# A change to a kernel

A Trainium2 kernel in Tile for eight cores. Each change is traced through the code before it is run; then its result is given, and at the end why.

## The inputs

From the reference program:

~~~python
kernel_name = 'mk_prb_d1_jaxref_r4_4adf6a'
~~~

The reference program's inputs, by name, type and shape, before any split over the cores:

~~~text
L0_attn_x: bfloat16 [1, 2048, 512]
L0_attn_x_q: bfloat16 [1, 1, 512]
L0_attn_x_k: bfloat16 [1, 1, 512]
L0_attn_x_v: bfloat16 [1, 1, 512]
L0_attn_Wq: bfloat16 [512, 512]
L0_attn_Wk: bfloat16 [512, 512]
L0_attn_Wv: bfloat16 [512, 512]
L0_attn_emb0: bfloat16 [1, 1, 512]
L0_attn_emb1: bfloat16 [1, 1, 512]
L0_ffn_Wr: bfloat16 [64, 512]
L0_ffn_router_bias: bfloat16 [64]
L0_ffn_affinity: bfloat16 [64, 4]
L0_ffn_te_W1: bfloat16 [256, 512]
L0_ffn_te_b1: bfloat16 [256]
L0_ffn_te_W2: bfloat16 [4, 256]
L0_ffn_te_b2: bfloat16 [4]
L0_ffn_Wg: bfloat16 [64, 512, 128]
L0_ffn_Wu: bfloat16 [64, 512, 128]
L0_ffn_Wd: bfloat16 [64, 128, 512]
L0_ffn_Sg: bfloat16 [2, 512, 512]
L0_ffn_Su: bfloat16 [2, 512, 512]
L0_ffn_Sd: bfloat16 [2, 512, 512]
~~~

## The kernel

This version passes the check below.

~~~python
import numpy as np
import ml_dtypes
import concourse.bass as bass
from concourse import mybir
from concourse.kernels.custom_comms.mesh import (
    tile_mesh_allgather_device,
    tile_mesh_alltoall_device,
)
BF = mybir.dt.bfloat16
F32 = mybir.dt.float32
I32 = mybir.dt.int32
U32 = mybir.dt.uint32
ALU = mybir.AluOpType
ACTF = mybir.ActivationFunctionType
AX = mybir.AxisListType
ALL = [list(range(8))]
NT = 18
CAP = 288
NX = NT - 8
T = 2048
TH = 0.001
def input_shard_spec():
    return {"L0_attn_x": (None, ("core_a", "core_b", "hbm"), None)}
def kernel(tc, ins, outs):
    nc = tc.nc
    x = ins["L0_attn_x"]
    out = outs[0]
    pid = nc.sync.partition_id()
    p_ = np.arange(128)
    e_ = np.arange(64)
    rows = lambda a: np.tile(np.asarray(a, dtype=np.float64)[None, :], (128, 1))
    neg = np.where(p_[None, :] >= p_[:, None], 0.0, -30000.0)
    parts_b = [
        ("ident", np.eye(128)), ("ones", np.ones((128, 128))),
        ("ustr", (p_[:, None] < p_[None, :]).astype(np.float64)), ("neg", neg),
        ("iota128", rows(p_)),
        ("rm64", rows(np.arange(128) % 64 != 0)), ("rm8", rows(e_ % 8 != 0)),
    ]
    parts_f = [
        ("b1c", rows((e_ // 8) * 64 * 128 + (e_ % 8) * 128)), ("iotahi", rows((np.arange(8)[:, None] * 64 + np.arange(NT)[None, :]).reshape(-1))), ("dconst", rows((7 - e_ % 8) * 128)),
        ("tl1", np.concatenate([p_[:, None] + 1 + 128 * i for i in range(2) for j in range(4)], 1)),
        ("src256", rows(np.arange(8) * 256)), ("iotx", rows(np.arange(NX))),
        ("ones", np.ones((128, 128))),
    ]
    def build(parts, dt):
        off, o = {}, 0
        for n, a in parts:
            off[n] = (o, a.shape[1])
            o += a.shape[1]
        return off, np.concatenate([a for _, a in parts], 1).astype(dt)
    offb, cb = build(parts_b, ml_dtypes.bfloat16)
    offf, cf = build(parts_f, np.float32)
    cb_d = nc.inline_tensor(cb, name="cst_b")
    cf_d = nc.inline_tensor(cf, name="cst_f")
    before_d = nc.inline_tensor(np.repeat((np.arange(8)[None, :] < np.arange(8)[:, None]).astype(np.float64), 128, axis=1).astype(ml_dtypes.bfloat16), name="cst_before")
    own_d = nc.inline_tensor(np.concatenate([np.eye(8), np.eye(8, k=-1)], 1).astype(np.float32), name="cst_own")
    xn_own_d = nc.dram_tensor("xn_own_d", [256, 512], BF)
    ret_d = nc.dram_tensor("ret_d", [8 * CAP, 512], BF)
    xn_all_d = ret_d[0:T, :]
    rcv_d = nc.dram_tensor("rcv_d", [8 * CAP + 128, 512], BF)
    from contextlib import ExitStack
    with ExitStack() as st:
        cst = st.enter_context(tc.tile_pool(name="cst", bufs=1))
        wk = st.enter_context(tc.tile_pool(name="wk", bufs=2))
        ps = st.enter_context(tc.tile_pool(name="ps", bufs=1, space=bass.MemoryType.PSUM))
        def ps1(tag, shape, dt=F32):
            return ps.tile(list(shape), dt, tag=tag, bufs=2 if tag in "Sg" else 1, name="ps" + tag)
        def psS(shape=(128, 512), dt=F32):
            return ps1("S", shape, dt)
        turn = [0]
        def psR(shape=(128, 512), dt=F32):
            turn[0] += 1
            return ps1("Sg"[turn[0] % 2], shape, dt)
        ET = mybir.EngineType
        with tc.manual_schedule():
            def after(dma, ev):
                tc.add_manual_dep(getattr(dma, "ins", dma), getattr(ev, "ins", ev).name, mybir.DependencyInfo(mybir.DependencyClass.Sync, mybir.DependencyReason.DATA), reason="keep the DMA rings short")
            cbt = cst.tile(list(cb.shape), BF, name="cbt")
            cft = cst.tile(list(cf.shape), F32, name="cft")
            B = lambda n: cbt[:, offb[n][0]:offb[n][0] + offb[n][1]]
            C = lambda n: cft[:, offf[n][0]:offf[n][0] + offf[n][1]]
            xo = cst.tile([128, 2, 512], BF, name="xo")
            Wr_n = cst.tile([64, 512], BF, name="Wr_n")
            te1_n = cst.tile([128, 2, 512], BF, name="te1_n")
            te2_n = cst.tile([4, 256], BF, name="te2_n")
            aff = cst.tile([128, 64, 4], BF, name="aff")
            b1 = cst.tile([128, 2], BF, name="b1")
            b2 = cst.tile([128, 4], BF, name="b2")
            rb = cst.tile([128, 64], BF, name="rb")
            bef = cst.tile([1, 1024], BF, name="bef")
            ownm = cst.tile([128, 16], F32, name="ownm")
            mix = cst.tile([128, 3, 4], BF, name="mix")
            wn = {c: cst.tile([128, 4, 512], BF, name="wn" + c) for c in "qkv"}
            def load_wn(c):
                return nc.sync.dma_start(out=wn[c][:], in_=ins["L0_attn_W" + c][:, :].rearrange("(o p) d -> p o d", p=128))
            nc.sync.dma_start(out=xo[:], in_=x[0].rearrange("(i p) d -> p i d", p=128))
            nc.scalar.dma_start(out=cbt[:], in_=cb_d[:, :])
            nc.sync.dma_start(out=Wr_n[:], in_=ins["L0_ffn_Wr"][:, :])
            nc.scalar.dma_start(out=te1_n[:], in_=ins["L0_ffn_te_W1"][:, :].rearrange("(o p) d -> p o d", p=128))
            nc.sync.dma_start(out=te2_n[:], in_=ins["L0_ffn_te_W2"][:, :])
            nc.scalar.dma_start(out=cft[:], in_=cf_d[:, :])
            for ci, c in enumerate("qkv"):
                nc.sync.dma_start(out=mix[:, ci, :], in_=ins["L0_attn_x_" + c][0, 0, :].rearrange("(k p) -> p k", p=128))
            nc.scalar.dma_start(out=b1[:], in_=ins["L0_ffn_te_b1"][:].rearrange("(o p) -> p o", p=128))
            nc.scalar.dma_start(out=b2[:], in_=ins["L0_ffn_te_b2"][:].partition_broadcast(128))
            nc.scalar.dma_start(out=rb[:], in_=ins["L0_ffn_router_bias"][:].partition_broadcast(128))
            load_wn("q")
            kbt = cst.tile([65, T], BF, name="kbt")
            qb = cst.tile([65, T], BF, name="qb")
            va = cst.tile([128, 16, 65], BF, name="va")
            zero = cst.tile([128, 512], BF, name="zero")
            nc.gpsimd.memset(zero[:], 0.0)
            nc.gpsimd.memset(kbt[64:65, :], 1.0)
            nc.gpsimd.memset(qb[64:65, :], 0.0)
            nc.gpsimd.memset(va[:, :, 64:65], 1.0)
            identb = B("ident")
            warm = cst.tile([1, 2], F32, name="warm")
            nc.gpsimd.memset(warm[:], 0.0)
            nc.scalar.activation(warm[:, 0:1], warm[:, 0:1], ACTF.Gelu)
            bs = cst.tile([128, 2, 6], F32, name="bs")
            mv = cst.tile([128, 2, 2], F32, name="mv")
            for i in range(2):
                nc.vector.bn_stats(bs[:, i, :], xo[:, i, :])
            for i in range(2):
                nc.vector.bn_aggr(mv[:, i, :], bs[:, i, :])
            rs = cst.tile([128, 2], F32, name="rs")
            ve = cst.tile([128, 2], F32, name="ve")
            nc.vector.tensor_scalar(ve[:], mv[:, :, 1], 1e-5, None, op0=ALU.add)
            mh = cst.tile([128, 2], F32, name="mh")
            nc.gpsimd.memset(mh[:], -0.5)
            nc.gpsimd.tensor_tensor(rs[:], ve[:], mh[:], op=ALU.pow)
            xn = cst.tile([128, 2, 512], BF, name="xn")
            for i in range(2):
                nc.vector.tensor_scalar(xn[:, i, :], xo[:, i, :], mv[:, i, 0:1], rs[:, i:i + 1], op0=ALU.subtract, op1=ALU.mult)
            xT = cst.tile([128, 4, 256], BF, name="xT")
            pt = ps1("t", [128, 4, 256], BF)
            for k in range(4):
                for i in range(2):
                    nc.tensor.transpose(pt[:, k, i * 128:(i + 1) * 128], xo[:, i, k * 128:(k + 1) * 128], identb)
            nc.scalar.copy(xT[:], pt[:])
            pw = ps1("o", [128, 4, 64], BF)
            for k in range(4):
                nc.tensor.transpose(pw[:, k, :], Wr_n[:, k * 128:(k + 1) * 128], identb[0:64, 0:64])
            WrT = cst.tile([128, 4, 64], BF, name="WrT")
            nc.vector.tensor_copy(WrT[:], pw[:])
            te1T = cst.tile([128, 4, 256], BF, name="te1T")
            pt3 = psS((128, 4, 256), BF)
            for k in range(4):
                for o in range(2):
                    nc.tensor.transpose(pt3[:, k, o * 128:(o + 1) * 128], te1_n[:, o, k * 128:(k + 1) * 128], identb)
            nc.scalar.copy(te1T[:], pt3[:])
            pt4 = ps1("y", [128, 2, 4], BF)
            for o in range(2):
                nc.tensor.transpose(pt4[:, o, :], te2_n[:, o * 128:(o + 1) * 128], identb[0:4, 0:4])
            te2T = cst.tile([128, 2, 4], F32, name="te2T")
            nc.vector.tensor_copy(te2T[:], pt4[:])
            pm = ps1("y", [128, 8])
            for k in range(4):
                for i in range(2):
                    nc.tensor.matmul(pm[:, k:k + 1], xn[:, i, k * 128:(k + 1) * 128], B("ones")[:, 0:1], start=(i == 0), stop=(i == 1))
            for k in range(4):
                nc.tensor.matmul(pm[:, 4 + k:5 + k], xn[:, 1, k * 128:(k + 1) * 128], identb[:, 127:128], start=True, stop=True)
            xms = cst.tile([128, 8], F32, name="xms")
            ev_xms = nc.vector.tensor_copy(xms[:], pm[:])
            xma = cst.tile([128, 8, 8], F32, name="xma")
            tile_mesh_allgather_device(tc, xma[:], xms[:], "R p k -> S p R k", replica_groups=ALL)
            nc.sync.dma_start(out=xn_own_d[:, :].rearrange("(i p) d -> p i d", p=128), in_=xn[:])
            after(load_wn("k"), ev_xms)
            nc.sync.dma_start(out=ownm[:], in_=own_d[bass.ds(pid, 1), :].partition_broadcast(128))
            nc.sync.dma_start(out=aff[:].rearrange("p e n -> p (e n)"), in_=ins["L0_ffn_affinity"][:, :].rearrange("e n -> (e n)").partition_broadcast(128))
            nc.sync.dma_start(out=bef[:], in_=before_d[bass.ds(pid, 1), :])
            emb = cst.tile([128, 2, 512], BF, name="emb")
            embh = cst.tile([128, 2, 64], BF, name="embh")
            for i in range(2):
                nc.sync.dma_start(out=emb[:, i, :], in_=ins[f"L0_attn_emb{i}"][0, 0, :].partition_broadcast(128))
                nc.sync.dma_start(out=embh[:, i, :], in_=ins[f"L0_attn_emb{i}"][0, 0, bass.ds(pid * 64, 64)].partition_broadcast(128))
            nc.sync.dma_start(out=rcv_d[8 * CAP:8 * CAP + 128, :], in_=zero[:])
            nc.sync.dma_start(out=ret_d[T:8 * CAP, :].rearrange("(n p) d -> p n d", p=128), in_=zero[:].unsqueeze(1).to_broadcast([128, 8 * CAP // 128 - 16, 512]))
            WgS = cst.tile([128, 2, 8, 4, 128], BF, name="WgS")
            WdS = cst.tile([128, 8, 512], BF, name="WdS")
            Sgu = cst.tile([128, 2, 2, 4, 512], BF, name="Sgu", tag="big0")
            Sg, Su = Sgu[:, 0], Sgu[:, 1]
            Sd = cst.tile([128, 2, 4, 512], BF, name="Sd")
            def load_w(w, h):
                nmn = ("Wg", "Wu")[w]
                return nc.sync.dma_start(out=WgS[:, w, h * 4:h * 4 + 4].rearrange("p e k f -> p e (k f)"), in_=ins["L0_ffn_" + nmn][bass.ds(pid * 8 + h * 4, 4), :, :].rearrange("e (p k) f -> p e (k f)", k=4))
            def load_d(h):
                return nc.sync.dma_start(out=WdS[:, h * 4:h * 4 + 4], in_=ins["L0_ffn_Wd"][bass.ds(pid * 8 + h * 4, 4), :, :].rearrange("e f d -> f e d"))
            def load_s(tl, nmn, i):
                return nc.sync.dma_start(out=tl[:, i], in_=ins["L0_ffn_" + nmn][i].rearrange("(k p) d -> p k d", p=128))
            tile_mesh_allgather_device(tc, xn_all_d, xn_own_d[:, :], replica_groups=ALL)
            xnT = cst.tile([128, 4, 257], BF, name="xnT")
            pt2 = psR((128, 4, 256), BF)
            for k in range(4):
                for i in range(2):
                    nc.tensor.transpose(pt2[:, k, i * 128:(i + 1) * 128], xn[:, i, k * 128:(k + 1) * 128], identb)
            nc.scalar.copy(xnT[:, :, 1:257], pt2[:])
            mixf = cst.tile([128, 3, 4], F32, name="mixf")
            nc.vector.tensor_copy(mixf[:], mix[:])
            D = cst.tile([128, 4, 256], BF, name="D")
            inT = cst.tile([128, 3, 4, 256], BF, name="inT")
            def mixin(ci):
                for k in range(4):
                    nc.scalar.activation(inT[:, ci, k, :], D[:, k, :], ACTF.Copy, scale=mixf[:, ci, k:k + 1])
            def mixadd(ci):
                nc.vector.tensor_add(inT[:, ci, :, :], inT[:, ci, :, :], xnT[:, :, 1:257])
            wT = {c: cst.tile([128, 4, 512], BF, name=f"wT{c}") for c in "qkv"}
            def wtrans(c):
                for h in range(2):
                    ptw = psR((128, 2, 512), BF)
                    for k in range(2):
                        for o in range(4):
                            nc.tensor.transpose(ptw[:, k, o * 128:(o + 1) * 128], wn[c][:, o, (2 * h + k) * 128:(2 * h + k + 1) * 128], identb)
                    nc.scalar.copy(wT[c][:, 2 * h:2 * h + 2, :], ptw[:])
            pr = ps1("o", [128, 3, 64])
            for k in range(4):
                nc.tensor.matmul(pr[:, 2, :], B("ones"), WrT[:, k, :], start=(k == 0), stop=(k == 3))
            for i in range(2):
                for k in range(4):
                    nc.tensor.matmul(pr[:, i, :], xT[:, k, i * 128:(i + 1) * 128], WrT[:, k, :], start=(k == 0), stop=(k == 3))
            cs = cst.tile([128, 64], F32, name="cs")
            nc.vector.tensor_copy(cs[:], pr[:, 2, :])
            Lraw = cst.tile([128, 2, 64], F32, name="Lraw")
            nm = cst.tile([128, 2], F32, name="nm")
            nc.vector.tensor_scalar(nm[:], mv[:, :, 0], -1.0, None, op0=ALU.mult)
            for i in range(2):
                tmp = wk.tile([128, 64], F32, name="tmpl")
                nc.vector.scalar_tensor_tensor(tmp[:], cs[:], nm[:, i:i + 1], pr[:, i, :], op0=ALU.mult, op1=ALU.add)
                nc.vector.tensor_scalar(Lraw[:, i, :], tmp[:], rs[:, i:i + 1], None, op0=ALU.mult)
            LBr = cst.tile([128, 2, 64], F32, name="LBr")
            bc2 = lambda ap: ap.unsqueeze(1).to_broadcast([128, 2, 64])
            nc.vector.tensor_tensor(LBr[:], Lraw[:], bc2(rb[:]), op=ALU.add)
            wtrans("q")
            xmT = cst.tile([128, 4], F32, name="xmT")
            nc.vector.tensor_reduce(out=xmT[:], in_=xma[:, :, 0:4].rearrange("p r k -> p k r"), axis=AX.X, op=ALU.add)
            xmh = cst.tile([128, 2, 4], BF, name="xmh")
            nc.vector.tensor_copy(xmh[:, 0, :], xmT[:])
            nc.vector.tensor_sub(xmh[:, 1, :], xmT[:], xmh[:, 0, :])
            prv = cst.tile([128, 4, 8], F32, name="prv")
            nc.vector.tensor_tensor(prv[:], xma[:, :, 4:8].rearrange("p r k -> p k r"), ownm[:, 8:16].unsqueeze(1).to_broadcast([128, 4, 8]), op=ALU.mult)
            with nc.allow_low_precision("one nonzero term"):
                nc.vector.tensor_reduce(out=xnT[:, :, 0], in_=prv[:], axis=AX.X, op=ALU.add)
            nc.vector.tensor_sub(D[:], xnT[:, :, 0:256], xnT[:, :, 1:257])
            ph = ps1("t", [128, 2])
            for o in range(2):
                for k in range(4):
                    for w in range(2):
                        nc.tensor.matmul(ph[:, o:o + 1], te1T[:, k, o * 128:(o + 1) * 128], xmh[:, w, k:k + 1], start=(k == 0 and w == 0), stop=(k == 3 and w == 1))
            h1 = cst.tile([128, 2, 128], F32, name="h1")
            for o in range(2):
                nc.scalar.activation(h1[:, o, :], ph[:, o:o + 1].to_broadcast([128, 128]), ACTF.Gelu, bias=b1[:, o:o + 1], scale=1.0 / T)
            pz = ps1("t", [128, 4])
            for o in range(2):
                nc.tensor.matmul(pz[:], h1[:, o, :], te2T[:, o, :], start=(o == 0), stop=(o == 1))
            nc.scalar.activation(warm[:, 1:2], warm[:, 1:2], ACTF.Exp)
            z = cst.tile([128, 4], F32, name="z")
            ev_z = nc.vector.tensor_add(z[:], pz[:], b2[:])
            zm = cst.tile([128, 4], F32, name="zm")
            nc.vector.tensor_reduce(out=zm[:, 0:1], in_=z[:], axis=AX.X, op=ALU.max, negate=True)
            nc.scalar.activation(z[:], z[:], ACTF.Exp, bias=zm[:, 0:1], accum_out=zm[:, 1:2])
            mixin(0)
            mixin(1)
            nc.vector.reciprocal(zm[:, 2:3], zm[:, 1:2])
            nc.vector.tensor_scalar(z[:], z[:], zm[:, 2:3], 0.5, op0=ALU.mult, op1=ALU.mult)
            dom = cst.tile([128, 64], F32, name="dom")
            nc.vector.tensor_scalar(dom[:], aff[:, :, 0], z[:, 0:1], None, op0=ALU.mult)
            for n in range(1, 4):
                nc.vector.scalar_tensor_tensor(dom[:], aff[:, :, n], z[:, n:n + 1], dom[:], op0=ALU.mult, op1=ALU.add)
            qks = cst.tile([128, 8, 256], BF, name="qks")
            qks4 = qks[:].rearrange("p (m two) t -> p two m t", two=2)
            def qk(ci, c, hs=None):
                for h in (range(2) if hs is None else hs):
                    pq = psR((128, 2, 256))
                    for m in range(2):
                        for k in range(4):
                            nc.tensor.matmul(pq[:, m, :], wT[c][:, k, (2 * h + m) * 128:(2 * h + m + 1) * 128], inT[:, ci, k, :], start=(k == 0), stop=(k == 3))
                    for two in range(2):
                        nc.scalar.copy(qks4[ci * 64:(ci + 1) * 64, two, 2 * h:2 * h + 2], pq[two * 64:(two + 1) * 64])
            LB = cst.tile([128, 2, 64], F32, name="LB")
            nc.vector.tensor_tensor(LB[:], LBr[:], bc2(dom[:]), op=ALU.add)
            v8 = cst.tile([128, 2, 8], F32, name="v8")
            rep = cst.tile([128, 2, 64], F32, name="rep")
            for i in range(2):
                nc.vector.max(v8[:, i, :], LB[:, i, :])
            nc.vector.memset(v8[:, :, 4:8], 3.0e38)
            for i in range(2):
                nc.vector.match_replace(out=rep[:, i, :], in_to_replace=v8[:, i, :], in_values=LB[:, i, :], imm_value=-3.0e38)
            M = cst.tile([128, 2, 64], BF, name="M")
            nc.vector.tensor_tensor(M[:], LB[:], rep[:], op=ALU.is_gt)
            pk = ps1("y", [128, 3, 64])
            for i in range(2):
                nc.tensor.matmul(pk[:, 0, :], B("ones"), M[:, i, :], start=(i == 0), stop=(i == 1))
            cown = cst.tile([1, 64], BF, name="cown")
            nc.scalar.copy(cown[:], pk[0:1, 0, :])
            mixadd(0)
            embm = cst.tile([128, 512], F32, name="embm")
            base = cst.tile([128, 2, 512], F32, name="base")
            cnt = cst.tile([1, 8, 64], BF, name="cnt")
            tile_mesh_allgather_device(tc, cnt[:], cown[:], "R p e -> S p R e", replica_groups=ALL)
            nc.gpsimd.tensor_tensor(embm[:], emb[:, 0, :], emb[:, 1, :], op=ALU.add)
            nc.gpsimd.tensor_scalar(embm[:], embm[:], 0.5, None, op0=ALU.mult)
            for i in range(2):
                nc.gpsimd.tensor_tensor(base[:, i, :], embm[:], xo[:, i, :], op=ALU.add)
            nc.tensor.matmul(pk[:, 1, :], B("ustr"), M[:, 0, :], start=True, stop=True)
            nc.tensor.matmul(pk[:, 2, :], B("ones"), M[:, 0, :], start=True, stop=False)
            nc.tensor.matmul(pk[:, 2, :], B("ustr"), M[:, 1, :], start=False, stop=True)
            pb = ps1("t", [128, 2, 64])
            inc = cst.tile([128, 2, 64], BF, name="inc")
            Mf = M[:].rearrange("p i e -> p (i e)")
            incf = inc[:].rearrange("p i e -> p (i e)")
            nc.vector.tensor_tensor_scan(incf, B("rm64"), Mf, 0.0, op0=ALU.mult, op1=ALU.add)
            rk = cst.tile([128, 3, 64], F32, name="rk")
            nc.vector.tensor_copy(rk[:], pk[:])
            nc.vector.tensor_mul(incf, incf, Mf)
            mixadd(1)
            for w in range(2):
                for r in range(8):
                    nc.tensor.matmul(pb[:, w, :], B("ones")[0:1, :] if w else bef[:, r * 128:(r + 1) * 128], cnt[:, r, :], start=(r == 0), stop=(r == 7))
            qk(0, "q")
            wtrans("k")
            qk(1, "k")
            mixin(2)
            A = cst.tile([128, 8, 256], BF, name="A", tag="te1T")
            tile_mesh_alltoall_device(tc, A[:], qks[:], "R p S t -> S p R t", replica_groups=ALL)
            loc = cst.tile([128, 64], F32, name="loc")
            nc.vector.tensor_tensor_scan(loc[:], B("rm8"), rk[:, 0, :], 0.0, op0=ALU.mult, op1=ALU.add)
            nc.vector.tensor_sub(loc[:], loc[:], rk[:, 0, :])
            Qp = cst.tile([128, 2, 64], F32, name="Qp")
            nc.vector.tensor_tensor(Qp[:], rk[:, 1:3, :], bc2(loc[:]), op=ALU.add)
            nc.vector.tensor_scalar(Qp[:], Qp[:], 511.0, -256.0, op0=ALU.min, op1=ALU.add)
            def pick(dst, src):
                for i in range(2):
                    for j in range(4):
                        junk = wk.tile([128, 64], F32, name="junk", bufs=4)
                        nc.vector.scalar_tensor_tensor(junk[:], inc[:, i, :], float(j + 1), src[:, i, :], op0=ALU.is_equal, op1=ALU.mult, accum_out=dst[:, i * 4 + j:i * 4 + j + 1])
            w8 = lambda n, dt=F32: cst.tile([128, 8], dt, name=n)
            nti = cst.tile([128, 2, 64], I32, name="nti")
            ev_cnt = nc.vector.tensor_scalar(nti[:, 0, :], pb[:, 1, :], 127.0, None, op0=ALU.add)
            after(load_s(Sg, "Sg", 0), ev_cnt)
            nc.vector.tensor_scalar(nti[:, 1, :], nti[:, 0, :], 7, None, op0=ALU.arith_shift_right)
            ntx = cst.tile([128, 64], F32, name="ntx")
            nc.vector.tensor_scalar(ntx[:], nti[:, 1, :], -1.0, 0.0, op0=ALU.add, op1=ALU.max)
            gr = cst.tile([128, 2, 64], F32, name="gr")
            nc.vector.tensor_tensor(gr[:], rk[:, 1:3, :], bc2(pb[:, 0, :]), op=ALU.add)
            Xi = cst.tile([128, 64], F32, name="Xi")
            nc.vector.tensor_tensor_scan(Xi[:], B("rm8"), ntx[:], 0.0, op0=ALU.mult, op1=ALU.add)
            dd = cst.tile([128, 64], F32, name="dd")
            nc.vector.tensor_sub(dd[:], Xi[:], ntx[:])
            nc.vector.tensor_scalar(dd[:], dd[:], 40.0, 128.0, op0=ALU.min, op1=ALU.mult)
            nc.vector.tensor_add(dd[:], dd[:], C("dconst"))
            tt = cst.tile([128, 2, 64], F32, name="tt")
            nc.vector.scalar_tensor_tensor(tt[:], gr[:], 128.0, bc2(dd[:]), op0=ALU.is_ge, op1=ALU.mult)
            nc.vector.tensor_tensor(gr[:], gr[:], bc2(C("b1c")), op=ALU.add)
            nc.vector.tensor_tensor(tt[:], tt[:], gr[:], op=ALU.add)
            nc.vector.scalar_tensor_tensor(tt[:], Qp[:], 65536.0, tt[:], op0=ALU.mult, op1=ALU.add)
            load_s(Su, "Su", 0)
            load_wn("v")
            pj = w8("pj")
            pick(pj, tt)
            pji = cst.tile([128, 5, 8], I32, name="pji")
            nc.vector.tensor_copy(pji[:, 0, :], pj[:])
            nc.vector.tensor_scalar(pji[:, 1, :], pji[:, 0, :], 7, 511, op0=ALU.arith_shift_right, op1=ALU.bitwise_and)
            nc.vector.tensor_scalar(pji[:, 2, :], pji[:, 0, :], 127, None, op0=ALU.bitwise_and)
            nc.vector.tensor_scalar(pji[:, 3, :], pji[:, 0, :], 16, None, op0=ALU.arith_shift_right)
            nc.vector.tensor_scalar(pji[:, 4, :], pji[:, 0, :], 16, 255, op0=ALU.arith_shift_right, op1=ALU.bitwise_and)
            hl = cst.tile([128, 4, 8], F32, name="hl")
            ev_hl = nc.vector.tensor_copy(hl[:], pji[:, 1:5, :])
            v1, ovq = w8("v1"), w8("ovq")
            v2 = hl[:, 3, :]
            nc.vector.tensor_scalar(ovq[:], hl[:, 2, :], CAP - 256.0, 1.0e6, op0=ALU.is_ge, op1=ALU.mult)
            nc.vector.tensor_scalar(v1[:], hl[:, 2, :], 0.0, -2.0, op0=ALU.is_ge, op1=ALU.mult)
            nc.vector.tensor_add(hl[:, 0, :], hl[:, 0, :], ovq[:])
            nc.vector.scalar_tensor_tensor(v1[:], v1[:], 1.0, C("tl1"), op0=ALU.add, op1=ALU.mult)
            hb = cst.tile([128, 4, 8], BF, name="hb")
            nc.vector.tensor_copy(hb[:, 1, :], hl[:, 1, :])
            nc.vector.tensor_copy(hb[:, 2, :], v1[:])
            nc.vector.tensor_copy(hb[:, 3, :], v2)
            shg = cst.tile([128, 8, 256], BF, name="shg", tag="wTk")
            shu = cst.tile([128, 8, 2, 256], BF, name="shu")
            def shared_in(m):
                pg = psR((128, 2, 256))
                for w, tl in ((0, Sg), (1, Su)):
                    for k in range(4):
                        nc.tensor.matmul(pg[:, w, :], tl[:, m // 4, k, (m % 4) * 128:(m % 4 + 1) * 128], xnT[:, k, 1:257], start=(k == 0), stop=(k == 3))
                nc.scalar.activation(shg[:, m, :], pg[:, 0, :], ACTF.Tanh, scale=0.5)
                nc.scalar.copy(shu[:, m], pg[:])
            load_w(0, 0)
            after(load_w(1, 0), ev_hl)
            load_d(0)
            load_w(0, 1)
            oh0 = cst.tile([128, 8, 128], BF, name="oh0", tag="xn")
            oh = cst.tile([128, 2, 8, 128], BF, name="oh")
            hoh = cst.tile([128, 8, 8 * NT], BF, name="hoh", tag="bef")
            ptb = ps1("o", [128, 2, 8 * NT])
            b8 = lambda ap, n: ap.unsqueeze(2).to_broadcast([128, 8, n])
            nc.vector.tensor_tensor(oh0[:], B("iota128").unsqueeze(1).to_broadcast([128, 8, 128]), b8(hb[:, 1, :], 128), op=ALU.is_equal)
            for c in range(8):
                nc.scalar.activation(oh[:, 0, c, :], oh0[:, c, :], ACTF.Copy, scale=v1[:, c:c + 1])
            for c in range(8):
                nc.vector.tensor_scalar(hoh[:, c, :], C("iotahi"), hl[:, 0, c:c + 1], None, op0=ALU.is_equal)
            nc.vector.tensor_tensor(oh[:, 1], oh0[:], b8(hb[:, 3, :], 128), op=ALU.mult)
            Xo = cst.tile([128, 8, 8], F32, name="Xo")
            nc.vector.tensor_tensor(Xo[:], Xi[:].rearrange("p (c e) -> p e c", c=8), ownm[:, 0:8].unsqueeze(1).to_broadcast([128, 8, 8]), op=ALU.mult)
            Xow = w8("Xow")
            nc.vector.tensor_reduce(out=Xow[:], in_=Xo[:], axis=AX.X, op=ALU.add)
            tec = cst.tile([128, NX, 8], F32, name="tec")
            nc.vector.tensor_tensor(tec[:], C("iotx").unsqueeze(2).to_broadcast([128, NX, 8]), Xow[:].unsqueeze(1).to_broadcast([128, NX, 8]), op=ALU.is_ge)
            shared_in(0)
            for w in range(2):
                for c in range(8):
                    nc.tensor.matmul(ptb[:, w, :], oh[:, w, c, :], hoh[:, c, :], start=(c == 0), stop=(c == 7))
            wtrans("v")
            tb = cst.tile([128, 8, 2, NT], BF, name="tb")
            nc.vector.tensor_copy(tb[:].rearrange("p s w n -> p w s n"), ptb[:].rearrange("p w (s n) -> p w s n", s=8))
            tef = cst.tile([128, NX], F32, name="tef")
            nc.vector.tensor_reduce(out=tef[:], in_=tec[:], axis=AX.X, op=ALU.add)
            tei = cst.tile([128, NX], I32, name="tei")
            nc.vector.tensor_scalar(tei[:], tef[:], 7.0, None, op0=ALU.min)
            mixadd(2)
            rt = cst.tile([128, 8, 2, NT], BF, name="rt")
            tile_mesh_alltoall_device(tc, rt[:].rearrange("p r v n -> p r (v n)"), tb[:].rearrange("p s v n -> p s (v n)"), "R p S f -> S p R f", replica_groups=ALL)
            wn_ = lambda n, dt=F32: cst.tile([128, NT], dt, name=n)
            nz = cst.tile([128, 8, NT], F32, name="nz")
            ev_nz = nc.vector.scalar_tensor_tensor(nz[:], rt[:, :, 0, :], 0.0, C("src256").unsqueeze(2).to_broadcast([128, 8, NT]), op0=ALU.not_equal, op1=ALU.mult)
            so, s1, s2, ab = wn_("so"), wn_("s1"), wn_("s2"), wn_("ab")
            nc.vector.tensor_reduce(out=so[:], in_=nz[:].rearrange("p r n -> p n r"), axis=AX.X, op=ALU.add)
            nc.vector.tensor_reduce(out=s1[:], in_=rt[:, :, 0, :].rearrange("p r n -> p n r"), axis=AX.X, op=ALU.add)
            nc.vector.scalar_tensor_tensor(ab[:], s1[:], -1.0, s1[:], op0=ALU.mult, op1=ALU.max)
            nc.vector.tensor_scalar(ab[:], ab[:], -1.0, 0.0, op0=ALU.add, op1=ALU.max)
            gidx, sidx = wn_("gidx", I32), wn_("sidx", I32)
            ev_g = nc.vector.tensor_tensor(gidx[:], ab[:], so[:], op=ALU.add)
            after(load_w(1, 1), ev_nz)
            load_d(1)
            vs = cst.tile([128, 2, 512], BF, name="vs", tag="xT")
            for i in range(2):
                pv_ = psR()
                for k in range(4):
                    nc.tensor.matmul(pv_[:], inT[:, 2, k, i * 128:(i + 1) * 128], wT["v"][:, k, :], start=(k == 0), stop=(k == 3))
                nc.scalar.activation(vs[:, i, :], pv_[:], ACTF.Tanh, scale=0.5)
            for m in range(1, 4):
                shared_in(m)
            _, xev = nc.values_load_multi_w_load_instructions(tei[0:1, 0:NX], engines=[ET.PE], min_val=0, max_val=7, skip_runtime_bounds_check_because="tei counts the experts already passed, at least 0, and is clamped to 7")
            Af = A[:].rearrange("p r t -> p (r t)")
            hold = cst.tile([128, T], BF, name="hold", tag="wnq")
            up = cst.tile([128, T], BF, name="up", tag="wnk")
            nc.vector.tensor_scalar(hold[:], Af, -TH, -0.5, op0=ALU.is_ge, op1=ALU.add)
            nc.vector.tensor_scalar(up[:], Af, TH, -0.5, op0=ALU.is_gt, op1=ALU.add)
            xgs = []
            for s in range(NT):
                xg = cst.tile([128, 512], BF, name=f"xg{s}")
                ev = nc.gpsimd.indirect_dma_start(out=xg[:], out_offset=None, in_=ret_d[:, :], in_offset=bass.IndirectOffsetOnAxis(ap=gidx[:, s:s + 1], axis=0))
                xgs.append(xg)
                if s == 7:
                    tile_mesh_alltoall_device(tc, va[:].rearrange("p (r i) f -> p r i f", i=2)[:, :, :, 0:64], vs[:], "R p i (S f) -> S p R i f", replica_groups=ALL)
                if s in (7, 9):
                    after(load_s((Sg, Su)[s == 9], ("Sg", "Su")[s == 9], 1), ev)
                if s in (13, 15):
                    after(load_s(Sd, "Sd", s == 15), ev)
            bits = cst.tile([128, T], BF, name="bits", tag="oh")
            nc.vector.tensor_tensor_scan(bits[:], up[:], hold[:], -0.5, op0=ALU.max, op1=ALU.min)
            nc.vector.tensor_reduce(out=s2[:], in_=rt[:, :, 1, :].rearrange("p r n -> p n r"), axis=AX.X, op=ALU.add)
            nc.vector.scalar_tensor_tensor(s2[:], so[:], CAP / 256.0, s2[:], op0=ALU.mult, op1=ALU.add)
            neg_ = wn_("neg_")
            nc.vector.tensor_scalar(neg_[:], s1[:], 0.0, 256.0, op0=ALU.is_lt, op1=ALU.mult)
            nc.vector.tensor_add(s2[:], s2[:], neg_[:])
            pad_ = wn_("pad_")
            nc.vector.tensor_scalar(pad_[:], s1[:], 0.0, 100000.0, op0=ALU.is_equal, op1=ALU.mult)
            nc.vector.tensor_add(sidx[:], s2[:], pad_[:])
            fst = {}
            def fT(s0, eng):
                pair = (s0, s0 + 1)
                ptx = ps1("t", [128, 2, 4, 128], BF)
                for b, s in enumerate(pair):
                    xgk = xgs[s][:].rearrange("s (p k) -> s k p", k=4)
                    for k in range(4):
                        nc.tensor.transpose(ptx[:, b, k, :], xgk[:, k, :], identb)
                xgT = wk.tile([128, 2, 4, 128], BF, name="xgT", bufs=2)
                eng(xgT[:, 0], ptx[:, 0])
                nc.scalar.copy(xgT[:, 1], ptx[:, 1])
                fst[s0] = xgT
            def fG(s0):
                pair = (s0, s0 + 1)
                xgT = fst[s0]
                pg = ps1("g", [128, 2, 2, 128])
                wdv = {}
                for b, s in enumerate(pair):
                    if s < 8:
                        wgv = lambda w, k: WgS[:, w, s, k, :]
                        wdv[s] = WdS[:, s, :]
                    else:
                        ev = xev[s - 8]
                        wgv = lambda w, k: WgS[:, w, bass.ds(ev, 1), k, :].rearrange("p a f -> p (a f)")
                        wdv[s] = WdS[:, bass.ds(ev, 1), :].rearrange("p a d -> p (a d)")
                    for w in range(2):
                        for k in range(4):
                            nc.tensor.matmul(pg[:, w, b, :], wgv(w, k), xgT[:, b, k, :], start=(k == 0), stop=(k == 3))
                th = wk.tile([128, 2, 128], F32, name="the", bufs=3)
                nc.scalar.activation(th[:], pg[:, 0], ACTF.Tanh, scale=0.5)
                fst[s0] = (pg, th, wdv)
            def fH(s0):
                pg, th, wdv = fst[s0]
                nc.vector.scalar_tensor_tensor(th[:], th[:], 1.0, pg[:, 0], op0=ALU.add, op1=ALU.mult)
                hT = wk.tile([128, 2, 128], BF, name="hT", bufs=3)
                nc.vector.tensor_tensor(hT[:], th[:], pg[:, 1], op=ALU.mult)
                fst[s0] = (hT, wdv)
            def fY(s0, eng):
                pair = (s0, s0 + 1)
                hT, wdv = fst[s0]
                py = ps1("y", [128, 2, 512])
                ye = wk.tile([128, 2, 512], BF, name="ye", bufs=3)
                for b, s in enumerate(pair):
                    nc.tensor.matmul(py[:, b, :], hT[:, b, :], wdv[s], start=True, stop=True)
                for b, s in enumerate(pair):
                    (nc.scalar.copy if b else eng)(ye[:, b, :], py[:, b, :])
                fst[s0] = ye
            def fS(s0):
                ye = fst[s0]
                for b, s in enumerate((s0, s0 + 1)):
                    ins_ = nc.gpsimd.indirect_dma_start(out=ret_d[:, :], out_offset=bass.IndirectOffsetOnAxis(ap=sidx[:, s:s + 1], axis=0), in_=ye[:, b, :], in_offset=None, bounds_check=8 * CAP - 1, oob_is_err=False)
                    ins_ = getattr(ins_, "ins", ins_)
                    if s:
                        tc.declare_no_dep(ins_, group="ret", reason="the slots of different tiles return to different rows")
                    tc.add_to_no_dep_group("ret", ins_)
            qt = qb[:].rearrange("p (g b i q) -> p g b i q", g=2, b=4, i=2)
            atts = [cst.tile([128, 8, 64], BF, name=f"att{i}") for i in range(2)]
            def score(i, g, jt):
                b0 = max(0, -((8 * g + i - jt) // 2))
                w = 512 - b0 * 128
                diag = 8 * g + 2 * b0 + i == jt
                pS = psS()
                nc.tensor.matmul(pS[:, 0:w], kbt[:, jt * 128:(jt + 1) * 128], qt[:, g, b0:4, i, :], start=True, stop=not diag)
                if diag:
                    nc.tensor.matmul(pS[:, 0:128], identb, B("neg"), start=False, stop=True)
                Pt = wk.tile([128, 512], BF, name="Pt", bufs=5)
                nc.scalar.activation(Pt[:, 0:w], pS[:, 0:w], ACTF.Exp, scale=4.0)
                return Pt, b0 * 128, w
            def value(i, g, jt, po, sc):
                Pt, lo, w = sc
                nc.tensor.matmul(po[:, lo:512], va[:, jt, :], Pt[:, 0:w], start=(jt == 0), stop=(jt == 8 * g + 6 + i))
            def norm_a(po):
                oT = wk.tile([65, 512], BF, name="oT")
                nc.vector.tensor_copy(oT[:], po[:])
                return oT
            def norm_b(i, g, oT):
                pot = psS((128, 4, 66), BF)
                for b in range(4):
                    nc.tensor.transpose(pot[:, b, 0:65], oT[:, b * 128:(b + 1) * 128], identb[0:65, 0:65])
                rd = wk.tile([128, 4], F32, name="rd")
                nc.vector.reciprocal(rd[:], pot[:, :, 64])
                nc.vector.tensor_scalar(rd[:], rd[:], 0.5, None, op0=ALU.mult)
                for b in range(4):
                    nc.vector.scalar_tensor_tensor(atts[i][:, g * 4 + b, :], pot[:, b, 0:64], rd[:, b:b + 1], dE[:], op0=ALU.mult, op1=ALU.mult)
            def attention(i):
                pend, tail = [], []
                for _ in range(1):
                    for g in range(2):
                        po = ps1("o", [65, 512])
                        for jt in range(8 * g + 7 + i):
                            pend.append((i, g, jt, po, score(i, g, jt)))
                            if len(pend) > 3:
                                v = pend.pop(0)
                                value(*v)
                                if tail and v[2] >= 1:
                                    norm_b(*tail.pop())
                                if v[2] == 8 * v[1] + 6 + v[0]:
                                    tail.append((v[0], v[1], norm_a(v[3])))
                            yield
                while pend:
                    v = pend.pop(0)
                    value(*v)
                if tail:
                    norm_b(*tail.pop())
                norm_b(i, 1, norm_a(po))
                yield
            units = [attention(i) for i in range(2)]
            def att_(n, i=0):
                for _ in range(n):
                    next(units[i], None)
            V_ = nc.vector.tensor_copy
            A_ = nc.scalar.copy
            hsT = cst.tile([128, 8, 256], BF, name="hsT", tag="wTq")
            def shared_h(m):
                nc.vector.scalar_tensor_tensor(hsT[:, m:m + 2, :], shg[:, m:m + 2, :], 1.0, shu[:, m:m + 2, 0, :], op0=ALU.add, op1=ALU.mult)
                nc.vector.tensor_tensor(hsT[:, m:m + 2, :], hsT[:, m:m + 2, :], shu[:, m:m + 2, 1, :], op=ALU.mult)
            fT(0, A_)
            nc.vector.tensor_copy(qb[0:64, :], bits[0:64, :])
            fG(0)
            fT(2, A_)
            fH(0)
            nc.vector.tensor_copy(kbt[0:64, :], bits[64:128, :])
            dE = cst.tile([128, 64], F32, name="dE")
            nc.vector.tensor_tensor(dE[:], embh[:, 1, :], embh[:, 0, :], op=ALU.subtract)
            am = cst.tile([128, 6], F32, name="am")
            def bits_max(q):
                nc.vector.tensor_reduce(out=am[:, 2 + q:3 + q], in_=bits[:, q * 512:(q + 1) * 512], axis=AX.X, op=ALU.max, apply_absolute_value=True)
            hm = cst.tile([128, 2, 8], I32, name="hm")
            ovf = w8("ovf")
            def ovf_bits():
                nc.vector.tensor_scalar(hm[:, 0, :], pji[:, 1, :], 63, None, op0=ALU.bitwise_and)
                nc.vector.tensor_scalar(hm[:, 1, :], pji[:, 1, :], 6, None, op0=ALU.arith_shift_right)
                nc.vector.tensor_scalar(ovf[:], hm[:, 0, :], float(NT), None, op0=ALU.is_ge)
                nc.vector.tensor_tensor(ovf[:], ovf[:], ovq[:], op=ALU.max)
                nc.vector.tensor_scalar(ovf[:], ovf[:], 1.0, None, op0=ALU.min)
            L = cst.tile([128, 2, 64], F32, name="L")
            nmx = cst.tile([128, 2, 4], F32, name="nmx")
            E = cst.tile([128, 2, 64], F32, name="E")
            sE = cst.tile([128, 2, 64], F32, name="sE")
            wj = w8("wj")
            def weights_a():
                nc.vector.tensor_tensor(L[:], Lraw[:], bc2(dom[:]), op=ALU.add)
                nc.vector.tensor_reduce(out=nmx[:, :, 0], in_=L[:], axis=AX.X, op=ALU.max, negate=True)
                for i in range(2):
                    nc.scalar.activation(E[:, i, :], L[:, i, :], ACTF.Exp, bias=nmx[:, i, 0:1], accum_out=nmx[:, i, 1:2])
                    nc.vector.scalar_tensor_tensor(sE[:, i, :], E[:, i, :], 1.0, M[:, i, :], op0=ALU.mult, op1=ALU.mult, accum_out=nmx[:, i, 2:3])
            bad = cst.tile([128, 1], BF, name="bad")
            def bad_a():
                nc.vector.tensor_reduce(out=am[:, 0:1], in_=ovf[:], axis=AX.X, op=ALU.max)
                nc.vector.tensor_reduce(out=am[:, 1:2], in_=am[:, 2:6], axis=AX.X, op=ALU.max)
                nc.vector.tensor_scalar(am[:, 1:2], am[:, 1:2], 0.5, 1.0, op0=ALU.is_le, op1=ALU.subtract)
                nc.vector.tensor_tensor(bad[:], am[:, 0:1], am[:, 1:2], op=ALU.subtract)
            badi = cst.tile([1, 1], I32, name="badi")
            def bad_b():
                pbad = ps1("t", [1, 1])
                nc.tensor.matmul(pbad[:], bad[:], B("ones")[:, 0:1], start=True, stop=True)
                nc.vector.tensor_scalar(badi[:], pbad[:], 0.0, None, op0=ALU.is_gt)
            nov, rrow = w8("nov"), w8("rrow")
            rri = w8("rri", I32)
            dg = cst.tile([128, 8, 128], BF, name="dg", tag="xn")
            def weights_c():
                nc.vector.scalar_tensor_tensor(nmx[:, :, 3], nmx[:, :, 1], 1e-8, nmx[:, :, 2], op0=ALU.mult, op1=ALU.add)
                nc.vector.reciprocal(nmx[:, :, 3], nmx[:, :, 3])
                nc.vector.tensor_scalar(nmx[:, :, 3], nmx[:, :, 3], 0.5, None, op0=ALU.mult)
                nc.vector.scalar_tensor_tensor(rrow[:], hm[:, 1, :], float(CAP), hl[:, 2, :], op0=ALU.mult, op1=ALU.add)
                nc.vector.tensor_scalar(rrow[:], rrow[:], 256.0, None, op0=ALU.add)
                nc.vector.tensor_scalar(nov[:], ovf[:], -1.0, 1.0, op0=ALU.mult, op1=ALU.add)
                for i in range(2):
                    nc.vector.scalar_tensor_tensor(wj[:, i * 4:i * 4 + 4], wj[:, i * 4:i * 4 + 4], nmx[:, i, 3:4], nov[:, i * 4:i * 4 + 4], op0=ALU.mult, op1=ALU.mult)
                nc.vector.scalar_tensor_tensor(rrow[:], ovf[:], 16384.0, rrow[:], op0=ALU.mult, op1=ALU.add)
                nc.vector.tensor_scalar(rri[:], rrow[:], 8.0 * CAP, None, op0=ALU.min)
                for c in range(8):
                    nc.vector.tensor_scalar(dg[:, c, :], identb, wj[:, c:c + 1], None, op0=ALU.mult)
            def weights_b(i):
                for j in range(4):
                    junk = wk.tile([128, 64], F32, name="junk", bufs=4)
                    nc.vector.scalar_tensor_tensor(junk[:], inc[:, i, :], float(j + 1), sE[:, i, :], op0=ALU.is_equal, op1=ALU.mult, accum_out=wj[:, i * 4 + j:i * 4 + j + 1])
            ex = {
                0: lambda: ovf_bits(),
                1: lambda: (bits_max(0), shared_h(0)),
                2: lambda: (bits_max(1), shared_h(2)),
                3: lambda: (bits_max(2), weights_a()),
                4: lambda: (bits_max(3), weights_b(0)),
                5: lambda: (weights_b(1), bad_a()),
                6: lambda: (bad_b(), shared_h(4)),
                7: lambda: weights_c(),
                8: lambda: shared_h(6),
            }
            for k in range(9):
                s0 = 2 * k
                if k < 7:
                    fT(s0 + 4, V_)
                att_(1)
                ex[k]()
                if k < 8:
                    fG(s0 + 2)
                if k in (1, 3, 5, 7):
                    shared_in(4 + k // 2)
                else:
                    att_(1)
                fY(s0, V_)
                fS(s0)
                if k < 8:
                    fH(s0 + 2)
                att_(1)
            att_(100)
            def shared_out(i):
                py = ps1("t", [128, 512])
                for m in range(8):
                    nc.tensor.matmul(py[:], hsT[:, m, i * 128:(i + 1) * 128], Sd[:, m // 4, m % 4, :], start=(m == 0), stop=(m == 7))
                nc.vector.scalar_tensor_tensor(base[:, i, :], py[:], 0.5, base[:, i, :], op0=ALU.mult, op1=ALU.add)
            shared_out(0)
            shared_out(1)
            bv = nc.values_load(badi[0:1, 0:1], engines=[ET.PE, ET.Activation, ET.DVE, ET.SP, ET.Pool], min_val=0, max_val=1)
            with tc.If(bv > 0):
                mx = cst.tile([128, 16, 4], F32, name="mx")
                nc.vector.memset(mx[:], -3.0e38)
                fbt = cst.tile([128, 1792], BF, name="fbt", tag="wnq")
                ml = cst.tile([128, 16, 65], BF, name="ml", tag="qks")
                fw = fbt[:, 0:1024].rearrange("p (w k f) -> p w k f", w=2, k=4)
                fd = fbt[:, 1024:1536]
                fh = fbt[:, 1536:1792]
                nc.vector.memset(ml[:], 0.0)
                for tt_ in range(16):
                    for c in range(tt_ // 4 + 1):
                        w = min(512, (tt_ + 1) * 128 - c * 512)
                        diag = c == tt_ // 4
                        pS = psS()
                        nc.tensor.matmul(pS[:, 0:w], qb[0:64, tt_ * 128:(tt_ + 1) * 128], kbt[0:64, c * 512:c * 512 + w], start=True, stop=not diag)
                        if diag:
                            nc.tensor.matmul(pS[:, w - 128:w], B("neg"), identb, start=False, stop=True)
                        nc.vector.tensor_reduce(out=mx[:, tt_, c:c + 1], in_=pS[:, 0:w], axis=AX.X, op=ALU.max)
                mx1 = cst.tile([128, 16], F32, name="mx1")
                nc.vector.tensor_reduce(out=mx1[:], in_=mx[:], axis=AX.X, op=ALU.max)
                nc.vector.tensor_scalar(ml[:, :, 64], mx1[:], -1.0, None, op0=ALU.mult)
                for tt_ in range(16):
                    pS = psS()
                    nc.tensor.matmul(pS[0:65, 0:128], ml[:, tt_, :], identb, start=True, stop=True)
                    nc.vector.tensor_copy(qb[64:65, tt_ * 128:(tt_ + 1) * 128], pS[64:65, 0:128])
                for g in range(2):
                    po = ps1("o", [65, 512])
                    for jt in range(8 * g + 7):
                        value(0, g, jt, po, score(0, g, jt))
                    norm_b(0, g, norm_a(po))
                fL = cst.tile([128, 2, 64], F32, name="fL")
                fE = cst.tile([128, 2, 64], F32, name="fE")
                fn = cst.tile([128, 2, 4], F32, name="fn")
                fo = cst.tile([128, 2, 64], F32, name="fo")
                nc.vector.tensor_tensor(fL[:], Lraw[:], bc2(dom[:]), op=ALU.add)
                nc.vector.tensor_reduce(out=fn[:, :, 0], in_=fL[:], axis=AX.X, op=ALU.max, negate=True)
                for i in range(2):
                    nc.scalar.activation(fE[:, i, :], fL[:, i, :], ACTF.Exp, bias=fn[:, i, 0:1], accum_out=fn[:, i, 1:2])
                    nc.vector.scalar_tensor_tensor(fE[:, i, :], fE[:, i, :], 1.0, M[:, i, :], op0=ALU.mult, op1=ALU.mult, accum_out=fn[:, i, 2:3])
                nc.vector.scalar_tensor_tensor(fn[:, :, 3], fn[:, :, 1], 1e-8, fn[:, :, 2], op0=ALU.mult, op1=ALU.add)
                nc.vector.reciprocal(fn[:, :, 3], fn[:, :, 3])
                nc.vector.memset(fo[:], 0.0)
                for i in range(2):
                    for j in range(4):
                        c = i * 4 + j
                        nc.vector.scalar_tensor_tensor(fL[:, i, :], inc[:, i, :], float(j + 1), ovf[:, c:c + 1].to_broadcast([128, 64]), op0=ALU.is_equal, op1=ALU.mult)
                        nc.vector.tensor_add(fo[:, i, :], fo[:, i, :], fL[:, i, :])
                    nc.vector.scalar_tensor_tensor(fE[:, i, :], fE[:, i, :], fn[:, i, 3:4], fo[:, i, :], op0=ALU.mult, op1=ALU.mult)
                ft = cst.tile([128, 256], F32, name="ft")
                with tc.For_i(0, 64) as fe:
                    for w, nmn in ((0, "Wg"), (1, "Wu")):
                        nc.sync.dma_start(out=fw[:, w], in_=ins["L0_ffn_" + nmn][bass.ds(fe, 1), :, :].rearrange("e (k p) f -> p (e k) f", p=128))
                    nc.sync.dma_start(out=fd, in_=ins["L0_ffn_Wd"][bass.ds(fe, 1), :, :].rearrange("e f d -> f (e d)"))
                    pS = psS((128, 2, 256))
                    for w in range(2):
                        for k in range(4):
                            nc.tensor.matmul(pS[:, w, :], fw[:, w, k, :], xnT[:, k, 1:257], start=(k == 0), stop=(k == 3))
                    nc.scalar.activation(ft[:], pS[:, 0, :], ACTF.Tanh, scale=0.5)
                    nc.vector.scalar_tensor_tensor(ft[:], ft[:], 1.0, pS[:, 0, :], op0=ALU.add, op1=ALU.mult)
                    nc.vector.scalar_tensor_tensor(fh, ft[:], 0.5, pS[:, 1, :], op0=ALU.mult, op1=ALU.mult)
                    for i in range(2):
                        pS = psS()
                        nc.tensor.matmul(pS[:], fh[:, i * 128:(i + 1) * 128], fd, start=True, stop=True)
                        nc.vector.scalar_tensor_tensor(base[:, i, :], pS[:], fE[:, i, bass.ds(fe, 1)], base[:, i, :], op0=ALU.mult, op1=ALU.add)
            tile_mesh_alltoall_device(tc, rcv_d[0:8 * CAP, :], ret_d[:, :], "R (S q) d -> S (R q) d", sizes={"q": CAP}, replica_groups=ALL)
            atr = [cst.tile([128, 8, 64], BF, name=f"atr{i}") for i in range(2)]
            def a2a(i):
                tile_mesh_alltoall_device(tc, atr[i][:], atts[i][:], "R p S f -> S p R f", replica_groups=ALL)
            rgs = []
            for c in range(8):
                rg = cst.tile([128, 512], BF, name=f"rg{c}", tag=f"xg{c}")
                nc.gpsimd.indirect_dma_start(out=rg[:], out_offset=None, in_=rcv_d[:, :], in_offset=bass.IndirectOffsetOnAxis(ap=rri[:, c:c + 1], axis=0))
                rgs.append(rg)
                if c == 3:
                    a2a(0)
            ga = cst.tile([128, 2, 2, 8, 256], BF, name="ga", tag="big0")
            def combine(i):
                pf = ps1("y", [128, 512])
                for j in range(4):
                    c = i * 4 + j
                    nc.tensor.matmul(pf[:], dg[:, c, :], rgs[c][:], start=(j == 0), stop=(j == 3))
                nc.vector.tensor_add(base[:, i, :], base[:, i, :], pf[:])
            def final(i):
                fin = cst.tile([128, 512], BF, name=f"fin{i}")
                nc.vector.tensor_add(fin[:], base[:, i, :], atr[i][:].rearrange("p r f -> p (r f)"))
                gv = [ga[:, i, h] for h in range(2)]
                with tc.collective(replica_groups=ALL, shared_outs=gv, sems=2) as cc:
                    for h in range(2):
                        cc.remote_dma_broadcast_einops(gv[h], fin[:, h * 256:(h + 1) * 256], remote_sem=cc.sems[h], repeat="R p d -> S p R d")
                    for h in range(2):
                        cc.wait_inc(cc.sems[h], 16, acquire=[gv[h]])
                for h in range(2):
                    nc.sync.dma_start(out=out[0].rearrange("(r i p) d -> p i r d", p=128, i=2)[:, i, :, h * 256:(h + 1) * 256], in_=gv[h])
            att_(18, 1)
            combine(0)
            final(0)
            att_(3, 1)
            combine(1)
            att_(100, 1)
            a2a(1)
            final(1)
~~~

## The check

Each version is built for the chip and then run in the instruction-level simulator with its race detector on. The run must end, and the outputs must be finite and agree with the reference within bounds. A version can fail by a data race, a semaphore race, a deadlock, NaN or inf, wrong values, a read of memory that it has not written, or a refusal by the build. The simulator fills memory that was never written with NaN and refuses most reads of bytes that still belong to an earlier tile. Tile gives a tile its slot at its first write; tiles of one tag take their slots in the order in which the code first writes them, while other ready work may be reordered; a deadlock over slots is found when the kernel is built.

## Change 1, to the kernel above

~~~diff
--- before.py
+++ after.py
@@ -14,7 +14,7 @@
 ACTF = mybir.ActivationFunctionType
 AX = mybir.AxisListType
 ALL = [list(range(8))]
-NT = 18
+NT = 10
 CAP = 288
 NX = NT - 8
 T = 2048
@@ -452,10 +452,10 @@
                 xgs.append(xg)
                 if s == 7:
                     tile_mesh_alltoall_device(tc, va[:].rearrange("p (r i) f -> p r i f", i=2)[:, :, :, 0:64], vs[:], "R p i (S f) -> S p R i f", replica_groups=ALL)
-                if s in (7, 9):
-                    after(load_s((Sg, Su)[s == 9], ("Sg", "Su")[s == 9], 1), ev)
-                if s in (13, 15):
-                    after(load_s(Sd, "Sd", s == 15), ev)
+                if s in (5, 6):
+                    after(load_s((Sg, Su)[s == 6], ("Sg", "Su")[s == 6], 1), ev)
+                if s in (8, 9):
+                    after(load_s(Sd, "Sd", s == 9), ev)
             bits = cst.tile([128, T], BF, name="bits", tag="oh")
             nc.vector.tensor_tensor_scan(bits[:], up[:], hold[:], -0.5, op0=ALU.max, op1=ALU.min)
             nc.vector.tensor_reduce(out=s2[:], in_=rt[:, :, 1, :].rearrange("p r n -> p n r"), axis=AX.X, op=ALU.add)
@@ -654,13 +654,13 @@
                 7: lambda: weights_c(),
                 8: lambda: shared_h(6),
             }
-            for k in range(9):
+            for k in range(5):
                 s0 = 2 * k
-                if k < 7:
+                if k < 3:
                     fT(s0 + 4, V_)
                 att_(1)
                 ex[k]()
-                if k < 8:
+                if k < 4:
                     fG(s0 + 2)
                 if k in (1, 3, 5, 7):
                     shared_in(4 + k // 2)
@@ -668,9 +668,12 @@
                     att_(1)
                 fY(s0, V_)
                 fS(s0)
-                if k < 8:
+                if k < 4:
                     fH(s0 + 2)
                 att_(1)
+            [ex[q]() for q in range(5, 9)]
+            shared_in(6)
+            shared_in(7)
             att_(100)
             def shared_out(i):
                 py = ps1("t", [128, 512])
~~~

### Trace

1. The diff, hunk by hunk.
 - `NT = 10` (was 18): alters `NX` (10 to 2), `iotahi`, `iotx`, `hoh`, `ptb`, `tb`, `rt`, `nz`, `gidx`/`sidx`, `tei`, and the number of `xg{s}` tiles.
 - The gather loop: the loads of `Sg`/`Su` half 1 move to s = 5, 6; those of `Sd` move to s = 8, 9.
 - The main loop: 5 trips, with guards `k < 3` for `fT` and `k < 4` for `fG` and `fH`. PSUM tags t, g, y, S and o are touched.
 - New tail: `[ex[q]() for q in range(5, 9)]`, then `shared_in(6)` and `shared_in(7)`, then `att_(100)`. It touches `wj`, `am`, `bad`, `badi`, `dg`, `hsT`, `shg` (tag `wTk`) and `shu`.

2. Shapes with NT = 10. `iotahi` has 8*10 = 80 columns, with values 64c + n for n < 10. `hoh` is [128, 8, 80] BF, 1280 bytes in tag `bef`, whose first tile takes 2048 bytes, so it fits. `ptb` is [128, 2, 80] fp32, 640 bytes, inside one 2 KiB bank. `tb` and `rt` are [128, 8, 2, 10], and the rearrange `"p w (s n) -> p w s n", s=8` splits 80 into 8 by 10. `iotx` has 2 columns and matches `tec` at [128, 2, 8]. `tei[0:1, 0:NX]` loads two values. All sizes follow the constant, and every tile affected shrinks or stays equal, so no space sum is needed.

3. Does any code still index slot 10 or above? The `xgs` list has 10 entries. `fT(0)` and `fT(2)` come before the loop. In the loop, `fT(s0 + 4)` runs for k = 0, 1, 2, giving 4, 6, 8, the last pair being 8 and 9. `fG(0)` is ahead of the loop, and `fG(s0 + 2)` for k = 0..3 gives 2, 4, 6, 8. `fH` has the same range. `fY` and `fS` run for 0, 2, 4, 6, 8. For s = 8 and 9, `xev[s - 8]` takes indices 0 and 1 of a two-entry list. `rg{c}` uses tags `xg0` to `xg7`, all of which exist. Each pair passes T, G, H, Y, S in that order.

4. Are two spare tiles enough for the tokens? Four choices for each of 2048 tokens over 64 experts give an average of 128 per expert, so an expert above 128 takes a spare tile, and a core may want more than two. Rows beyond that are caught: `nc.vector.tensor_scalar(ovf[:], hm[:, 0, :], float(NT), ...op0=ALU.is_ge)` marks hidden slot numbers of 10 or more. The number stays representable: `dd` is capped at 40 tiles, and 7 + 40 is below 64, so the 6-bit mask keeps it. No `iotahi` column equals such a number, so nothing of it is sent. `nov` zeroes its weight and `rri` goes to row 8*CAP, which is filled from `zero`. `badi` then opens `tc.If(bv > 0)`, where `fo` and `fE` add the missing experts. More traffic in that branch costs time, and the values should be complete by design. Whether the drawn counts overflow cannot be read from the page.

5. The moved loads. At s = 5, `(Sg, Su)[s == 6]` is `Sg`, index 1; at s = 6 it is `Su`. At s = 8, `s == 9` is False, half 0; at s = 9, half 1. `Sg[:, 1]` and `Su[:, 1]` are read by `shared_in(4)` to `shared_in(7)`, all later in the code. `Sd` is read by `shared_out`, later still. Each load is written before its readers, and each `after` names the gather just issued, so nothing waits backwards.

6. The loop's remaining calls. k = 0: `ex[0]`, `ovf_bits`. k = 1: `bits_max(0), shared_h(0)`, then `shared_in(4)`. k = 2: `bits_max(1), shared_h(2)`. k = 3: `bits_max(2), weights_a()`, then `shared_in(5)`. k = 4: `bits_max(3), weights_b(0)`. `shared_h(0)` and `shared_h(2)` read m = 0..3, which `shared_in(0)` and the loop `range(1, 4)` wrote before. So far each read has its writer ahead of it.

7. In the removed trips k = 5 and k = 7 the old loop called `shared_in(4 + k // 2)`, that is `shared_in(6)` and `shared_in(7)`, and at k = 8 it called `ex[8]`. There `shared_h(6)` followed both. What order does the new tail have? The list comprehension runs to its end first: `ex[5]` is `weights_b(1), bad_a()`; `ex[6]` is `bad_b(), shared_h(4)`; `ex[7]` is `weights_c()`; `ex[8]` is `shared_h(6)`. Only then come `shared_in(6)` and `shared_in(7)`.

8. Check the earlier tail members. `bad_a` reads `am[:, 2:6]`, filled by the four `bits_max` calls at k = 1..4, and `ovf` from k = 0. `weights_c` reads `wj` in full, from `weights_b(0)` and `weights_b(1)`, and `nmx` from `weights_a`. `shared_h(4)` reads `shg[:, 4:6]` and `shu[:, 4:6]`, from `shared_in(4)` at k = 1 and `shared_in(5)` at k = 3. These are in order.

9. Now `shared_h(6)`. Its first instruction reads `shg[:, 6:8, :]` and `shu[:, 6:8, 0, :]`. The writers of those bytes are only `nc.scalar.activation(shg[:, m, :], ...)` and `nc.scalar.copy(shu[:, m], pg[:])` with m = 6 and 7, and both are traced after the read. Could dependency tracking put them first? No: a write traced after a read is a write-after-read, so the write waits for the read.

10. What lies in those bytes? `shu` has a tag of its own and slot blocks 6 and 7 were never written. `shg` has tag `wTk`, the slot of `wT["k"]`, [128, 4, 512] BF = 4096 bytes; `shg` is 8*256*2 = 4096 bytes. Blocks 6 and 7 are bytes 3072 to 4095 of the partition, last written by `wtrans("k")`, so they belong to the earlier tile. The simulator refuses such a read. Had it gone on, NaN from `shu` would enter `hsT[:, 6:8]` and reach `base` through `shared_out`.

11. PSUM slots in the tail: `bad_b` takes tag t after the last `fT`, and `shared_in(6)` and `shared_in(7)` use S and g through `psR`, each with two buffers and readers traced at once after them. No unreleased holder appears, and program order of first writes is consistent, so no cycle at build follows.

12. Weighing. The out-of-order read in `shared_h(6)` holds on every schedule and does not depend on the input; it comes before the fallback branch and the outputs. NaN would be only the consequence. The forecast is a refused read of bytes that `shared_in(6)` and `shared_in(7)` had not yet written, with stale `wTk` data in `shg` and unwritten memory in `shu`.

Verdict before the run: it reads memory that it has not written, or goes out of bounds (chance of passing: 3 in 100).

### Result

The version read memory that it had not written, or went out of bounds.

~~~text
concourse.bass_interp.WorkerFailure: Worker process crashed during simulation: 1 (exit code 1), 2 (exit code 1), 3 (exit code 1), 4 (exit code 1), 5 (exit code 1), 6 (exit code 1), 7 (exit code 1), 8 (exit code 1)
Worker 1 raised RuntimeError: Attempt to read data for sbuf tensor shg_553 (id: 99) accessed memory that's potentially conflicting with
- wTk_258 (line 207, id: 50)
(The other workers' errors are in this exception's `raised`, and on stderr.)
~~~

## Trying a fix

Steps 7, 9 and 10 already found this fault. The message's `shg_553` is the tile that `ex[8]`, `shared_h(6)`, reads before `shared_in(6)` and `shared_in(7)` write it; `wTk_258`, line 207, is the earlier tile of tag `wTk`. The calls only need exchanging.

~~~diff
--- before.py
+++ after.py
@@ -672,7 +672,7 @@
                     fH(s0 + 2)
                 att_(1)
-            [ex[q]() for q in range(5, 9)]
             shared_in(6)
             shared_in(7)
+            [ex[q]() for q in range(5, 9)]
             att_(100)
             def shared_out(i):
~~~

Both calls now write blocks 6 and 7 of `shg` and `shu` before `shared_h(6)` reads them, and their S and g slots have readers traced at once, so no slot cycle arises. No space is added. The hidden risk is the fallback: two spare tiles per core are probably too few for experts averaging 128 tokens, so `tc.If(bv > 0)` is likely entered and must supply the missing experts within bounds. Its code looks complete, which favours a pass. Chance of passing: 79 in 100.

The patched version passed the check.

The pass confirms that `shared_in(6)` and `shared_in(7)` had only to precede the list; the patched version was not run on a chip. The patch cures the fault and gives up no part of the change: both calls still follow the shortened loop. That two spare tiles were too few, and that `tc.If(bv > 0)` was entered, stays a forecast; the run shows neither, only that the outputs agree within bounds.

## Why change 1 failed

Dependency tracking follows the order in which the code writes the calls: a write that stands after a read waits for that read and cannot feed it. Before the change, the trips k = 5 and k = 7 made both `shared_in` calls ahead of `ex[8]` at k = 8.

A chip would be harmed too (not run): `hsT[:, 6:8]` would be formed from old weights and unset `shu` bytes, and `shared_out` adds half its product with `Sd` to `base`.

The trace in hindsight. Step 9 decided it, with step 10 supplying the bytes.

Step 2 holds on a recount: `hoh` goes from 144 to 80 columns for each choice, `ptb` from 288 to 160 and `NX` from 10 to 2. Step 4 is false in one count: it ends the slot numbers at 7 + 40, but `gr` adds its own tile number, at most 15 for 2048 tokens, so the greatest is 62. That is still below 64, so the 6-bit mask keeps it and the step's conclusion stands.

The pass of the patched version settles, for the simulator, that ten slots per core give values within bounds on the drawn inputs (step 4). The failing run reached the simulator, so the tail's PSUM order as first written builds (step 11). Whether the fallback branch was entered is not shown.

To carry over. When a loop is shortened and its lost calls are appended after it, check for each block of a shared tile that the producer call still precedes the consumer call in the new order.
